# A change to a kernel

A Trainium2 kernel in raw Bass. Each change is traced through the code before it is run; then its result is given, and at the end why.

## The inputs

From the reference program:

~~~python
kernel_name = 'mk_decoder_postln_d1_seqx_r4_422b66'
~~~

The reference program's inputs, by name, type and shape:

~~~text
x: float32 [16, 128, 1024]
ctx_4096: float32 [16, 128, 1024]
L0_attn_W_in: float32 [4096, 1024]
L0_attn_conv_w: float32 [2048, 4]
L0_attn_conv_b: float32 [2048]
L0_attn_W_x: float32 [96, 2048]
L0_attn_W_dt: float32 [2048, 64]
L0_attn_b_dt: float32 [2048]
L0_attn_A_log: float32 [2048, 16]
L0_attn_D: float32 [2048]
L0_attn_W_out: float32 [1024, 2048]
L0_xattn_Wq: float32 [512, 128]
L0_xattn_Wk: float32 [512, 128]
L0_xattn_Wv: float32 [512, 128]
L0_xattn_Wo: float32 [128, 512]
L0_xattn_bo: float32 [128]
L0_xattn_g: float32 [1, 128, 1]
L0_ffn_router_w: float32 [4, 1024]
L0_ffn_A: float32 [4, 16, 1024]
L0_ffn_B: float32 [4, 1024, 16]
~~~

## The kernel

This version passes the check below. Parts that the changes do not touch are left out, as marked.

~~~python
from contextlib import ExitStack
import numpy as np
import concourse.bass as bass
from concourse import mybir
ALU = mybir.AluOpType
ACT = mybir.ActivationFunctionType
F32 = mybir.dt.float32
AX_X = mybir.AxisListType.X
LN_EXP_SET = "natural_log_exp_and_others"
P = 128
BATCH, SEQ, H = 16, 128, 1024
TOK = BATCH * SEQ
D_IN, N, R = 2048, 16, 64
DT = D_IN // P
KC = H // P
GB = 4
GT = GB * SEQ
NG = TOK // GT
QD = 4
NQ = DT // QD
NS = NG * NQ
TT = TOK // P
SS = R + 2 * N
# ... lines 24 to 31 left out
HALF = 512
LN_EPS, RMS_EPS = 1e-5, 1e-6
GATE_STEPS = 12
# ... lines 35 to 48 stand in the diff
def has_x(s):
    return 0 <= s and LEAD + QD * s < NG * DT
def job(s, name):
    kind, i = name[0], int(name[1])
    if kind == "X":
        return ("X", LEAD + QD * s + i) if has_x(s) else None
    if kind == "O":
        return ("O", 2 * QD * (s - 1) + i) if s > 0 else None
# ... lines 57 to 62 stand in the diff
        found += [j for j in (job(s, name) for name in ORDER[s % NQ]) if j]
        found += [("Y", QD * s + i) for i in range(QD)]
    return found + [("O", 2 * QD * (NS - 1) + c) for c in range(2 * QD)]
JOBS = jobs()
PLACE = {j: k for k, j in enumerate(JOBS)}
TILES = [j for j in JOBS if j[0] in "XZ"]
TILE = {j: w for w, j in enumerate(TILES)}
SEMS = """const_loaded taps_loaded pool_const zeroed rows_set a_exp a_neg da_zero
# ... lines 71 to 78 stand in the diff
q_mm q_max q_sub q_exp q_sum q_rec q_norm qt_mm qs_ok out_mm sq_ok
ssq_mm ssq_ln rnorm_ok y2a y2_ok l2_stats l2_aggr l2_eps l2_rstd x2_ok x2t_mm x2t_ok
ra_mm gate_step lg_neg gate_exp mg_ok mgt_mm mgt_ok delta_mm x3_add x3_ok""".split()
def program(nc, a, out):
    u_d = nc.dram_tensor("u_scratch", (DT, P, TOK), F32, kind="Internal").ap()
    b_d = nc.dram_tensor("b_scratch", (N, TOK), F32, kind="Internal").ap()
    x1_d = nc.dram_tensor("x1_scratch", (BATCH, P, H), F32, kind="Internal").ap()
    with ExitStack() as ctx:
        def sb(name, shape):
            return ctx.enter_context(nc.sbuf_tensor(name, shape, F32))
        S = {name: ctx.enter_context(nc.semaphore(name)) for name in SEMS}
# ... lines 90 to 96 stand in the diff
                return v
# ... lines 98 to 104 stand in the diff
        uq = [at(20480 + 2048 * i, QD, GT) for i in range(2)]
        dt = [at(24576 + 2048 * i, QD, GT) for i in range(2)]
        dtu = at(28672, QD, GT)
        zs = at(30720, QD, GT)
        acc = at(32768, GB, QD * P)
        yq = at(34816, QD, GT)
# ... lines 111 to 113 left out
        cv = [at(40960 + GT * i, GT) for i in range(3)]
        sgx = at(42496, GT)
        sgz = at(43008, GT)
        part = at(43520, 2, QD * P)
# ... lines 118 to 123 stand in the diff
        cT = at(3072, NT, P)
        ek = at(4096, OT, H)
        ekT = at(8192, NT, HID)
# ... lines 127 to 151 left out
        rbuf = sb("rbuf", [P, GB, H])
        wdt = sb("wdt", [P, QD * P])
        tsb = sb("tsb", [P, GT])
        taps = sb("taps", [P, DT, 5])
        a_sb = sb("a_sb", [P, DT, N])
        cg = sb("cg", [P, GB, N])
        dsk = sb("dsk", [P, DT])
        idle = sb("idle", [P, 1])
        ident = sb("ident", [P, P])
        mhalf = sb("mhalf", [P, GB])
        ss3 = sb("ss3", [P, 3, GB])
        st1 = sb("st1", [P, GB, 2, 6])
        mv1 = sb("mv1", [P, GB, 2])
# ... lines 165 to 170 left out
        def bank(i):
            return banks[i // 2][:, (i % 2) * HALF:(i % 2 + 1) * HALF]
        def home(kind, i):
            return bank(4 + PLACE[kind, i] % 4)
        def by_seq(ap):
            return ap.rearrange("p (b t) -> p b t", b=GB)
        def of_tok(g):
            return slice(g * GT, (g + 1) * GT)
# ... lines 179 to 182 left out
        def sync_weights(sp, kind, i, h):
# ... lines 184 to 186 left out
            elif w >= 2:
                before, last = TILES[w - 2]
                sp.wait_ge(S["x_mm" if before == "X" else "z_mm"], last + 1)
            dst = wr[w % 2][:, 4 * h:4 * h + 4, :].rearrange("p k m -> p (k m)")
# ... lines 191 to 194 left out
            sp.dma_start(dst, src).then_inc(S[f"w_loaded{2 * (w % 2) + h}"], 16)
# ... lines 196 to 199 left out
        def sync_xz(sp, g, h):
            after(sp, "z_mm", DT * g)
            sp.dma_start(xz[:, 4 * h:4 * h + 4, :], a["xT"][:, 4 * h:4 * h + 4, of_tok(g)])\
                .then_inc(S[f"xz_loaded{h}"], 16)
        def sync_xx(sp, g, h):
            if g > 1:
                sp.wait_ge(S["x_mm"], DT * g)
            sp.dma_start(xx[:, 4 * h:4 * h + 4, :], a["xT"][:, 4 * h:4 * h + 4, of_tok(g)])\
                .then_inc(S[f"xx_loaded{h}"], 16)
        def sync_store_u(sp, m):
            sp.wait_ge(S["u_ok"], m + 1)
            sp.dma_start(u_d[m % DT][:, of_tok(m // DT)], cv[m % 3]).then_inc(S[f"u_stored{m % 3}"], 16)
        def sync_u(sp, s):
            g, q = divmod(s, NQ)
            after(sp, "fin", QD * (s - 1))
# ... lines 215 to 217 left out
            sp.dma_start(uq[s % 2], u_d[QD * q:QD * (q + 1), :, of_tok(g)].rearrange("d p t -> p d t"))\
                .then_inc(S[f"u_loaded{s % 2}"], 16)
        def sync_wdt(sp, s):
            q = s % NQ
            if s == 0:
                sp.wait_ge(S["rows_set"], 1)
            after(sp, "dt_mm", QD * s)
            cols = slice(QD * P * q, QD * P * (q + 1))
            sp.dma_start(wdt[0:R, :], a["WdtT"][:, cols]).then_inc(S["wdt_loaded"], 16)
            sp.dma_start(wdt[96:97, :], a["b_dt"][:, cols]).then_inc(S["wdt_loaded"], 16)
        def sync_b(sp, s, j):
# ... lines 229 to 238 stand in the diff
            after(sp, "o_mm", 8 * (s - 1) + 4 * h)
            dst = wo
            if s == NS and h == 1:
                sp.wait_ge(S["z_mm"], NG * DT)
                sp.wait_ge(S["x_mm"], NG * DT)
                dst = wo_end
            sp.dma_start(dst, a["WoutT"][(s - 1) % NQ][:, :, HALF * h:HALF * (h + 1)])\
                .then_inc(S["wo_loaded"], 16)
        def sync_rows(sp, g):
            sp.wait_ge(S["bt_rows"], g + 1)
            sp.dma_start(b_d[:, of_tok(g)], tsb[R:R + N, :]).then_inc(S["b_stored"], 16)
        def sync_residual(sp, g):
            after(sp, "x1_stored", 16 * g)
            sp.dma_start(rbuf[:, :, :], a["x"][g]).then_inc(S["r_loaded"], 16)
        def sync_x1(sp, g):
            sp.wait_ge(S["ln_ok"], GB * (g + 1))
            sp.dma_start(x1_d[GB * g:GB * (g + 1)].rearrange("b p h -> p b h"), rbuf[:, :, :])\
                .then_inc(S["x1_stored"], 16)
        def sync_step(sp, s):
            g, q = divmod(s, NQ)
            more, mine = s + 1 < NS, has_x(s)
            Z = [QD * s + i for i in range(QD)]
# ... lines 261 to 267 stand in the diff
            sync_ahead(sp, "Z", Z[0], 1)
            if has_x(s - 1) or s == 0:
# ... lines 270 to 276 stand in the diff
                sync_ahead(sp, "Z", Z[1], 0)
# ... lines 278 to 314 stand in the diff
            sync_ahead(sp, "Z", Z[3], 0)
            sync_ahead(sp, "Z", Z[3], 1)
# ... lines 317 to 330 stand in the diff
            sp.wait_ge(S["x3_ok"], b + 1)
            sp.dma_start(out[bass.ds(b, 1)].rearrange("a p h -> (a p) h"), x3)\
                .then_inc(S["out_stored"], 16)
# ... lines 334 to 337 left out
        def sync_seq(sp, b, store=None, context=True):
# ... lines 339 to 355 left out
        def pe_tile(pe, kind, i, k):
# ... lines 357 to 365 left out
            last = nc.tensor.matmul(home(kind, i), wr[w % 2][:, k, :], x[:, k, :], start=(k == 0),
# ... lines 367 to 371 left out
        def pe_dt(pe, i):
            s = i // QD
            pe_room(pe, "D", i)
            pe.wait_ge(S["wdt_loaded"], 32 * (s + 1))
            pe.wait_ge(S["bt_rows"], s // NQ + 1)
            nc.tensor.matmul(home("D", i), wdt[:, (i % QD) * P:(i % QD + 1) * P], tsb[:, :],
                             start=True, stop=True).then_inc(S["dt_mm"], 1)
        def pe_out(pe, i, k):
            s, c = divmod(i, 8)
            h, b = divmod(c, GB)
            if k == 0:
                pe_room(pe, "O", i)
                pe.wait_ge(S["fin"], QD * (s + 1))
                pe.wait_ge(S["wo_loaded"], 16 * (2 * s + h + 1))
            w = wo_end if s == NS - 1 and h == 1 else wo
            last = nc.tensor.matmul(home("O", i), yq[:, k, b * P:(b + 1) * P], w[:, k, :],
# ... lines 388 to 390 left out
        def pe_ssm(pe, p):
            pe.wait_ge(S["u_ok"], 2 * p + 2)
            after(pe, "ss_added", p)
            if p == 0:
                pe.wait_ge(S["const_loaded"], C0)
            for b in range(GB):
                for m in (2 * p, 2 * p + 1):
                    last = nc.tensor.matmul(bank(2)[:, b * SS:(b + 1) * SS], cv[m % 3][:, b * P:(b + 1) * P],
                                            wxT[:, m % DT, :], start=(m == 2 * p), stop=(m == 2 * p + 1))
            last.then_inc(S["ss_mm"], 1)
        def pe_rows(pe, g):
            pe.wait_ge(S["ss_normed"], 3 * GB * (g + 1))
            for b in range(GB):
                last = nc.tensor.transpose(bank(2)[0:SS, b * P:(b + 1) * P], ssn[:, b, :], ident[:, :])
            last.then_inc(S["bt_mm"], 1)
        def pe_filler(pe, s, p):
            sizes = SIZES[s % NQ]
            lo, hi = sum(sizes[:p]), sum(sizes[:p + 1])
            start = 0
            for name in ORDER[s % NQ]:
                found = job(s, name)
                for k in range(STEPS[name[0]]):
                    if lo <= start + k < hi and found:
# ... lines 414 to 416 left out
                        elif kind == "O":
# ... lines 418 to 422 left out
        def pe_step(pe, s):
            g, q = divmod(s, NQ)
            for n in range(N):
                U = N * s + n
# ... lines 427 to 434 stand in the diff
                                                   ident[:, :])
                    last.then_inc(S["t_done"], 1)
                pe.wait_ge(S["scan_ok"], QD * (U + 1))
                if n == 2 and (has_x(s - 1) or s == 0):
                    pe.wait_ge(S["ss_added"], (LEAD + QD * s) // 2)
                if n == 5 and q == NQ - 1 and s + 1 < NS:
# ... lines 441 to 444 left out
                turn(1)
                pe_filler(pe, s, 2 * n)
# ... lines 447 to 468 stand in the diff
                pe.wait_ge(S["cn_loaded"], 16 * b + 16)
            else:
                pe.wait_ge(S["k_exp"], 4 * b + o)
            for h in range(2):
                last = nc.tensor.matmul(bank(2 + h), wk[:, o * P:(o + 1) * P],
                                        cn[:, h * HALF:(h + 1) * HALF], start=True, stop=True)
            last.then_inc(S["k_mm"], 1)
        def pe_keys_turn(pe, b, t):
# ... lines 477 to 479 left out
            elif t == 1:
# ... lines 481 to 483 left out
            dst = bank(4 + 2 * (t % 2))
            for o in range(OT):
                last = nc.tensor.transpose(dst[:, o * P:(o + 1) * P], ek[:, o, t * P:(t + 1) * P],
                                           ident[:, :])
            last.then_inc(S["et_mm"], 1)
        def pe_context(pe, b, ts):
# ... lines 490 to 492 left out
            for t in ts:
                last = nc.tensor.matmul(bank(6), cT[:, t, :], ekT[:, t, :], start=(t == 0),
# ... lines 495 to 497 left out
        def pe_values(pe, b):
            pe.wait_ge(S["g_ok"], b + 1)
            for h in range(HEADS):
                rows = slice(DH * (h % 2), DH * (h % 2 + 1))
                last = nc.tensor.matmul(bank(6)[rows, (h // 2) * P:(h // 2 + 1) * P],
                                        gT[:, h * DH:(h + 1) * DH], ph[:, h, :], start=True, stop=True)
            last.then_inc(S["mt_mm"], 1)
        def pe_query(pe, b, t):
# ... lines 506 to 508 left out
            nc.tensor.matmul(bank(t % 2), x1[:, t * P:(t + 1) * P], wq, start=True, stop=True)\
# ... lines 510 to 566 left out
        def pe_gated(pe, b):
            pe.wait_ge(S["mg_ok"], b + 1)
            nc.tensor.transpose(bank(7)[:, 0:P], mg, ident[:, :]).then_inc(S["mgt_mm"], 1)
# ... lines 570 to 581 left out
        def act_base(act, m):
# ... lines 583 to 588 left out
            nc.scalar.activation(cv[m % 3], home("X", m), ACT.Identity, bias=taps[:, d, 4:5],
                                 scale=taps[:, d, 3:4]).then_inc(S["conv_base"], 1)
        def act_x_exp(act, m):
            act.wait_ge(S["conv_done"], m + 1)
            after(act, "u_ok", m)
            nc.scalar.activation(sgx, cv[m % 3], ACT.Exp, scale=-1.0).then_inc(S["sx_exp"], 1)
# ... lines 595 to 597 left out
        def act_x_sig(act, m):
            act.wait_ge(S["sx_ln"], m + 1)
            nc.scalar.activation(sgx, sgx, ACT.Exp, scale=-1.0).then_inc(S["sx_ok"], 1)
        def act_z_copy(act, j):
            act.wait_ge(S["z_mm"], j + 1)
            after(act, "fin", j - QD + 1)
            nc.scalar.activation(zs[:, j % QD, :], home("Z", j), ACT.Copy).then_inc(S["z_copied"], 1)
        def act_z_exp(act, j):
            after(act, "z_ok", j)
            nc.scalar.activation(sgz, home("Z", j), ACT.Exp, scale=-1.0).then_inc(S["z_exp"], 1)
# ... lines 608 to 610 left out
        def act_z_sig(act, j):
            act.wait_ge(S["z_ln"], j + 1)
            nc.scalar.activation(sgz, sgz, ACT.Exp, scale=-1.0).then_inc(S["z_sig"], 1)
        def act_dt_abs(act, j):
            s = j // QD
            act.wait_ge(S["dt_mm"], j + 1)
            after(act, "dtu_ok", s - 1)
            nc.scalar.activation(dt[s % 2][:, j % QD, :], home("D", j), ACT.Abs).then_inc(S["dt_abs"], 1)
        def act_dt_exp(act, j):
            d = dt[j // QD % 2][:, j % QD, :]
            act.wait_ge(S["dt_abs"], j + 1)
            nc.scalar.activation(d, d, ACT.Exp, scale=-1.0).then_inc(S["dt_exp"], 1)
        def act_dt_ln(act, j):
            d = dt[j // QD % 2][:, j % QD, :]
            act.wait_ge(S["dt_exp"], j + 1)
            nc.scalar.activation(d, d, ACT.Ln, bias=1.0).then_inc(S["dt_ln"], 1)
        def act_ss_square(act, g):
            act.wait_ge(S["ss_added"], DT // 2 * (g + 1))
            after(act, "bt_mm", g)
            after(act, "cg_ok", g)
            nc.scalar.activation(ssn, ssacc, ACT.Square).then_inc(S["ss_square"], 1)
        def act_ss_norm(act, g, j):
            lo, hi = PROJ[j]
            act.wait_ge(S["ss_rstd"], g + 1)
            for b in range(GB):
                nc.scalar.activation(ssn[:, b, lo:hi], ssacc[:, b, lo:hi], ACT.Copy, scale=ss3[:, j, b:b + 1])\
                    .then_inc(S["ss_normed"], 1)
        def act_ss(act, g):
# ... lines 639 to 641 left out
            nc.scalar.activation(ss3[:, :, :], ss3[:, :, :], ACT.Exp, scale=-0.5).then_inc(S["ss_rstd"], 1)
        def act_ln_apply(act, g, t):
            act.wait_ge(S["ln_shift"], g + 1)
            nc.scalar.activation(rbuf[:, t, :], rbuf[:, t, :], ACT.Identity, bias=nm1[:, t:t + 1],
                                 scale=ve1[:, t:t + 1]).then_inc(S["ln_ok"], 1)
        def act_part(act, s, n):
            act.wait_ge(S["t_done"], QD * (N * s + n + 1))
            if n == 0:
                after(act, "yt_mm", QD * s)
                act.wait_ge(S["cg_ok"], s // NQ + 1)
                dst = acc[:, OWN, :]
            else:
                after(act, "sum_ok", (N - 1) * s + max(n - 2, 0))
# ... lines 655 to 660 stand in the diff
            Z, D = QD * s, QD * (s + 1)
            X = LEAD + QD * s
            e = 4 * n + slot
# ... lines 664 to 672 left out
            if e == 17:
                if q == NQ - 1 and more:
# ... lines 675 to 681 left out
            if q == 1 and g > 0 and e in (21, 22, 23, 27):
                act_ln_apply(act, g - 1, (21, 22, 23, 27).index(e))
# ... lines 684 to 689 left out
            if q < NQ - 1:
# ... lines 691 to 796 left out
        def act_step(act, s):
            q = s % NQ
            for n in range(N):
                U = N * s + n
                for i in range(QD):
                    if n == 0:
                        act.wait_ge(S["dt_ok"], QD * s + i + 1)
                    after(act, "scan_ok", QD * U + i - 1)
                    nc.scalar.activation(by_seq(bank(i % 2))[:, :, 1:SEQ],
                                         by_seq(dt[s % 2][:, i, :])[:, :, 1:SEQ], ACT.Exp,
# ... lines 807 to 812 stand in the diff
            if o == 0:
                act.wait_ge(S["et_mm"], 8 * b)
# ... lines 815 to 817 left out
        def act_sequence(act, b, keys, tail):
            for t in range(SLOTS):
                if t < 4:
                    for r in (2 * t, 2 * t + 1):
# ... lines 822 to 824 left out
                        nc.scalar.activation(ekT[:, r, :], bank(4 + 2 * (r % 2)), ACT.Copy)\
                            .then_inc(S["et_ok"], 1)
                if keys and t - 1 in KEY_SLOTS:
                    act_keys(act, b + 1, KEY_SLOTS.index(t - 1))
# ... lines 829 to 833 left out
                if t >= 3:
# ... lines 835 to 838 left out
                    nc.scalar.activation(qs[:, :, r * P:(r + 1) * P],
                                         bank(4).rearrange("p (o n) -> p o n", o=OT), ACT.Copy)\
                        .then_inc(S["qs_ok"], 1)
                if t == 7:
                    act.wait_ge(S["g_mm"], b + 1)
                    act.wait_ge(S["mt_mm"], b)
                    nc.scalar.activation(gT, bank(6), ACT.Copy).then_inc(S["g_ok"], 1)
                if tail and t in ACT_TAIL_LATE:
                    ACT_TAIL_LATE[t](act, b - 1)
        def act_attended(act, b, h):
# ... lines 849 to 854 left out
            nc.scalar.activation(sq[:, half], bank(5 + 2 * h), ACT.Square, bias=bov[:, 0:1])
            nc.scalar.activation(ob[:, half], bank(5 + 2 * h), ACT.Identity, bias=gb[:, 0:1],
                                 scale=gs[:, 0:1]).then_inc(S["sq_ok"], 1)
        def act_norm(act, b):
            act.wait_ge(S["y2a"], b)
            for h in range(2):
                act.wait_ge(S["ssq_mm"], 2 * b + h + 1)
                nc.scalar.activation(rnorm[:, h * HALF:(h + 1) * HALF], bank(5 + 2 * h), ACT.Ln)\
                    .then_inc(S["ssq_ln"], 1)
            act.wait_ge(S["ssq_ln"], 2 * b + 2)
            nc.scalar.activation(rnorm, rnorm, ACT.Exp, scale=-0.5).then_inc(S["rnorm_ok"], 1)
        def act_x2_turned(act, b):
            for h in range(2):
# ... lines 868 to 870 left out
                nc.scalar.activation(x2T[:, 4 * h:4 * h + 4, :],
                                     bank(5 + 2 * h).rearrange("p (k t) -> p k t", k=4), ACT.Copy)\
# ... lines 873 to 876 left out
        def act_gated_turned(act, b):
            act.wait_ge(S["mgt_mm"], b + 1)
            nc.scalar.activation(mgT, bank(7)[:, 0:P], ACT.Copy).then_inc(S["mgt_ok"], 1)
# ... lines 880 to 886 left out
        def pool_rstd(pool, g):
            pool.wait_ge(S["ln_eps"], g + 1)
            nc.gpsimd.tensor_tensor(ve1[:, :], ve1[:, :], mhalf[:, 0:GB], ALU.pow).then_inc(S["ln_rstd"], 1)
        def pool_sums(pool, s, n):
            if n == 0:
                return
            pool.wait_ge(S["part_ok"], N * s + n + 1)
# ... lines 894 to 899 stand in the diff
        def pool_z(pool, j):
            v = zs[:, j % QD, :]
            pool.wait_ge(S["z_sig"], j + 1)
            nc.gpsimd.tensor_tensor(v, v, sgz, ALU.mult).then_inc(S["z_ok"], 1)
        def pool_step(pool, s):
            g, q = divmod(s, NQ)
            mine, mined = has_x(s), has_x(s - 1)
            Z, X = QD * s, LEAD + QD * s
            pool.wait_ge(S["dt_ok"], QD * (s + 1))
            pool.wait_ge(S[f"u_loaded{s % 2}"], 16 * (s // 2 + 1))
            after(pool, "bm_ok", N * s)
            nc.gpsimd.tensor_tensor(dtu, dt[s % 2], uq[s % 2], ALU.mult).then_inc(S["dtu_ok"], 1)
            pool.wait_ge(S["dtu_ok"], s + 1)
            for n in range(N):
# ... lines 914 to 919 stand in the diff
                    pool_u(pool, X - 2)
                if n == 3 and (mined or s == 0):
                    pool_u(pool, X - 1)
                if n == 6:
                    pool_z(pool, Z)
                if n == (8 if q < NQ - 1 else 11):
                    pool_z(pool, Z + 1)
                if n == 10 and mine:
                    pool_u(pool, X)
                if n == (12 if q < NQ - 1 else 14):
# ... lines 930 to 941 stand in the diff
        def pool_sequence(pool, b, tail):
            for t in range(NT):
                pool.wait_ge(S["q_rec"], 8 * b + t + 1)
                v = qe[:, t, :].rearrange("p (h d) -> p h d", h=HEADS)
                nc.gpsimd.tensor_tensor(v, v, qr[:, t % 2, :][:, :, None].broadcast_to([P, HEADS, DH]),
                                        ALU.mult).then_inc(S["q_norm"], 1)
# ... lines 948 to 955 left out
        def dve_taps(dve, m):
            dve.wait_ge(S["conv_base"], m + 1)
            c = by_seq(cv[m % 3])
            for sh in range(1, 4):
                if sh > 1:
                    dve.wait_ge(S["conv_tap"], 2 * m + sh - 1)
                last = nc.vector.scalar_tensor_tensor(
                    c[:, :, sh:SEQ], by_seq(home("X", m))[:, :, 0:SEQ - sh], taps[:, m % DT, 3 - sh:4 - sh],
                    c[:, :, sh:SEQ], ALU.mult, ALU.add)
                last.then_inc(S["conv_tap" if sh < 3 else "conv_done"], 1)
        def dve_ss_add(dve, p):
            v = ssacc.rearrange("p b s -> p (b s)")
            dve.wait_ge(S["ss_mm"], p + 1)
            if p % (DT // 2) == 0:
                last = nc.vector.tensor_copy(v, bank(2)[:, 0:GB * SS])
            else:
                dve.wait_ge(S["ss_added"], p)
                last = nc.vector.tensor_tensor(v, v, bank(2)[:, 0:GB * SS], ALU.add)
            last.then_inc(S["ss_added"], 1)
        def dve_ss_stats(dve, g):
            dve.wait_ge(S["ss_square"], g + 1)
            for j, (lo, hi) in enumerate(PROJ):
                nc.vector.tensor_reduce(ss3[:, j, :], ssn[:, :, lo:hi], AX_X, ALU.add)\
                    .then_inc(S["ss_sum"], 1)
            dve.wait_ge(S["ss_sum"], 3 * (g + 1))
            nc.vector.tensor_scalar(ss3[:, 0, :], ss3[:, 0, :], 1.0 / R, RMS_EPS, ALU.mult, ALU.add)\
                .then_inc(S["ss_mean"], 1)
            nc.vector.tensor_scalar(ss3[:, 1:3, :], ss3[:, 1:3, :], 1.0 / N, RMS_EPS, ALU.mult, ALU.add)\
                .then_inc(S["ss_mean"], 1)
        def dve_rows(dve, g):
            dve.wait_ge(S["bt_mm"], g + 1)
            after(dve, "dt_mm", DT * g)
            after(dve, "b_stored", 16 * g)
            nc.vector.tensor_copy(tsb[0:SS, :], bank(2)[0:SS, :]).then_inc(S["bt_rows"], 1)
        def dve_dt(dve, j):
            d = dt[j // QD % 2][:, j % QD, :]
            dve.wait_ge(S["dt_ln"], j + 1)
            nc.vector.scalar_tensor_tensor(d, home("D", j), 0.0, d, ALU.max, ALU.add)\
                .then_inc(S["dt_ok"], 1)
        def dve_scan(dve, U, i):
            if i == 0:
                dve.wait_ge(S["bm_ok"], U + 1)
            dve.wait_ge(S["exp_ok"], QD * U + i + 1)
            h = hb[U % 4][:, i * GT:(i + 1) * GT]
# ... lines 1000 to 1015 stand in the diff
        def dve_out(dve, s, c):
            i = 8 * (s - 1) + c
            h, b = divmod(c, GB)
            v = rbuf[:, b, h * HALF:(h + 1) * HALF]
            if c == 0 and (s - 1) % NQ == 0:
                dve.wait_ge(S["r_loaded"], 16 * ((s - 1) // NQ + 1))
            dve.wait_ge(S["o_mm"], i + 1)
            after(dve, "r_added", 8 * (s - 1))
            nc.vector.tensor_tensor(v, home("O", i), v, ALU.add).then_inc(S["r_added"], 1)
        def dve_ln_stats(dve, g):
            dve.wait_ge(S["r_added"], 8 * NQ * (g + 1))
            for t in range(GB):
# ... lines 1028 to 1032 left out
            for t in range(GB):
# ... lines 1034 to 1036 left out
            nc.vector.tensor_scalar(ve1[:, :], mv1[:, :, 1:2].rearrange("p a b -> p (a b)"), LN_EPS, None,
                                    ALU.add).then_inc(S["ln_eps"], 1)
        def dve_ln_shift(dve, g):
            dve.wait_ge(S["ln_rstd"], g + 1)
            nc.vector.scalar_tensor_tensor(nm1[:, :], mv1[:, :, 0:1].rearrange("p a b -> p (a b)"), -1.0,
                                           ve1[:, :], ALU.mult, ALU.mult).then_inc(S["ln_shift"], 1)
        def dve_between(dve, s, n):
            g, q = divmod(s, NQ)
            more, mine, mined = s + 1 < NS, has_x(s), has_x(s - 1)
            D, X = QD * (s + 1), LEAD + QD * s
            late = q == NQ - 1
# ... lines 1048 to 1070 left out
            if s > 0:
                for c in range(7):
                    if n == ((3, 4, 4, 5) if late else (7, 8, 9, 9))[c] if c < 4 else n == (14, 15, 15)[c - 4]:
# ... lines 1074 to 1087 stand in the diff
                dve_between(dve, s, n)
            if s > 0:
                dve_out(dve, s, 7)
            def skip(i):
                dve.wait_ge(S["yt_mm"], QD * s + i + 1)
                d = QD * (s % NQ) + i
                y = home("Y", QD * s + i)
                nc.vector.scalar_tensor_tensor(y, uq[s % 2][:, i, :], dsk[:, d:d + 1], y, ALU.mult, ALU.add)\
                    .then_inc(S["fin1"], 1)
            after(dve, "o_mm", 8 * s)
            skip(0)
            for i in range(QD):
# ... lines 1100 to 1102 left out
                dve.wait_ge(S["fin1"], QD * s + i + 1)
                nc.vector.tensor_tensor(yq[:, i, :], home("Y", QD * s + i), zs[:, i, :], ALU.mult)\
                    .then_inc(S["fin"], 1)
        def dve_keys(dve, b, o):
# ... lines 1107 to 1111 left out
            nc.vector.tensor_scalar(nkm[:, o:o + 1], km[:, o:o + 1], -1.0, None, ALU.mult)\
                .then_inc(S["k_neg"], 1)
        def dve_keys_scale(dve, b):
# ... lines 1115 to 1117 left out
            nc.vector.tensor_scalar(rk[:, :], rk[:, :], DH ** -0.5, None, ALU.mult).then_inc(S["rk2"], 1)
        def dve_values(dve, b):
# ... lines 1120 to 1122 left out
            nc.vector.tensor_tensor(mt, bank(6).rearrange("p (o c) -> p o c", o=OT),
                                    rk[:, :][:, :, None].broadcast_to([P, OT, P]), ALU.mult)\
                .then_inc(S["mt_ok"], 1)
        def dve_sequence(dve, b, keys, tail):
            def start(t):
                ps = bank(t % 2).rearrange("p (h d) -> p h d", h=HEADS)
# ... lines 1129 to 1136 left out
            def denominator(t):
                dve.wait_ge(S["q_exp"], 8 * b + t + 1)
                nc.vector.tensor_reduce(qz[:, t % 2, :], qe[:, t, :].rearrange("p (h d) -> p h d", h=HEADS),
                                        AX_X, ALU.add).then_inc(S["q_sum"], 1)
# ... lines 1141 to 1172 left out
        def dve_second_sum(dve, b):
            dve.wait_ge(S["rnorm_ok"], b + 1)
            dve.wait_ge(S["sq_ok"], 2 * b + 2)
            nc.vector.scalar_tensor_tensor(ob, rnorm, 1e12, ob, ALU.min, ALU.mult).then_inc(S["y2a"], 1)
# ... lines 1177 to 1179 left out
            nc.vector.tensor_tensor(x2, ob, xres, ALU.add).then_inc(S["y2_ok"], 1)
# ... lines 1181 to 1184 left out
        def dve_gates(dve, b):
# ... lines 1186 to 1196 left out
            nc.vector.tensor_scalar(nlm[:, :], nlm[:, :], -1.0, None, ALU.mult).then_inc(S["lg_neg"], 1)
# ... lines 1198 to 1213 left out
        def dve_third_sum(dve, b):
            dve.wait_ge(S["out_stored"], 16 * b + ONE)
            for h in range(2):
                half = slice(h * HALF, (h + 1) * HALF)
                dve.wait_ge(S["delta_mm"], 2 * b + h + 1)
                nc.vector.tensor_tensor(x3[:, half], bank(5 + 2 * h), x2[:, half], ALU.add)\
# ... lines 1220 to 1232 left out
        def _(sp):
# ... lines 1234 to 1242 left out
            for dst, name in consts0:
                sp.dma_start(dst, a[name]).then_inc(S["const_loaded"], 16)
            for m in range(LEAD):
# ... lines 1246 to 1252 left out
                    sync_u(sp, 0)
                if m == 10:
                    sync_residual(sp, 0)
# ... lines 1256 to 1265 stand in the diff
            sync_wo(sp, NS, 1)
            sp.wait_ge(S["fin"], QD * NS)
            sp.wait_ge(S["x1_stored"], 16 * (NG - 1))
            for dst, name in consts2:
                sp.dma_start(dst, a[name]).then_inc(S["p2_const"], 16)
# ... lines 1271 to 1282 left out
        def _(pe):
# ... lines 1284 to 1298 left out
            for s in range(NS):
                pe_step(pe, s)
            for c in range(4):
                for k in range(QD):
                    pe_out(pe, 8 * (NS - 1) + c, k)
# ... lines 1304 to 1315 left out
            pe.wait_ge(S["r_added"], 8 * NS)
# ... lines 1317 to 1323 left out
        def _(act):
# ... lines 1325 to 1344 left out
            for s in range(NS):
                act_step(act, s)
            for n in (N - 2, N - 1):
                act_part(act, NS - 1, n)
# ... lines 1349 to 1352 left out
            for t in range(GB):
# ... lines 1354 to 1360 left out
        def _(pool):
            nc.gpsimd.memset(ident[:, :], 0.0)
# ... lines 1363 to 1371 left out
            nc.gpsimd.affine_select(out=ident[:, :], in_=ident[:, :], compare_op=ALU.not_equal, fill=1.0,
# ... lines 1373 to 1375 left out
                pool_u(pool, m)
            for s in range(NS):
                pool_step(pool, s)
# ... lines 1379 to 1384 stand in the diff
            pool_rstd(pool, NG - 1)
            with nc.gpsimd.Fori(1, BATCH) as b:
                pool_sequence(pool, b, tail=True)
# ... lines 1388 to 1390 left out
        def _(dve):
# ... lines 1392 to 1394 left out
            for i in range(2):
                last = nc.vector.memset(by_seq(bank(i))[:, :, 0:1], 0.0)
            last.then_inc(S["da_zero"], 1)
            for m in range(LEAD):
                dve_taps(dve, m)
                if m == 1:
                    dve.wait_ge(S["a_exp"], 1)
                    nc.vector.tensor_scalar(a_sb[:, :, :], a_sb[:, :, :], -1.0, None, ALU.mult)\
# ... lines 1403 to 1413 left out
            for s in range(NS):
                dve_step(dve, s)
            for c in range(4):
                dve_out(dve, NS, c)
# ... lines 1418 to 1423 left out
            nc.vector.tensor_scalar(gs[:, :], bov[:, 1:2], float(np.sqrt(SEQ)), None, ALU.mult)\
                .then_inc(S["gs_ok"], 1)
            dve.wait_ge(S["gs_ok"], 1)
            nc.vector.tensor_tensor(gb[:, :], gs[:, :], bov[:, 0:1], ALU.mult).then_inc(S["gs_ok"], 1)
# ... lines 1428 to 1484 left out
~~~

## The check

Each version is built for the chip and then run in the instruction-level simulator with its race detector on. The run must end, and the outputs must be finite and agree with the reference within bounds. A version can fail by a data race, a semaphore race, a deadlock, NaN or inf, wrong values, a read of memory that it has not written, or a refusal by the build. The simulator fills memory that was never written with NaN and refuses most reads of bytes that still belong to an earlier tile.

## Change 1, to the kernel above

~~~diff
--- before.py
+++ after.py
@@ -35,14 +35,17 @@
 PROJ = ((0, R), (R, R + N), (R + N, SS))
 OWN = GB - 1
 ONE = 1
+SPLIT = OWN - 1
+SHARED = (0, 3, 6, 9, 12)
+KEPT = OWN * N - len(SHARED)
 LEAD = 5 * QD
 ORDER = ["Z0 X0 Z1 D0 X1 D1 Z2 D2 O0 O1 O2 O3 D3 X2 Z3 X3 O4 O5 O6 O7".split()] * (NQ - 1) + \
     ["Z0 X0 O0 O1 O2 O3 D0 Z1 D1 X1 D2 Z2 D3 X2 Z3 X3 O4 O5 O6 O7".split()]
 STEPS = {"Z": KC, "X": KC, "O": QD, "D": 1}
-EVEN = [(7, 3), (2, 2), (2, 3), (3, 4), (2, 3), (4, 4), (3, 3), (3, 3), (3, 3), (3, 4), (3, 3), (3, 3), (2, 3), (2, 3),
-        (4, 4), (3, 3)]
-LATE = [(7, 3), (2, 2), (2, 3), (4, 4), (3, 3), (3, 3), (3, 3), (2, 3), (4, 4), (2, 3), (3, 3), (3, 4), (2, 3), (2, 3),
-        (4, 4), (3, 3)]
+EVEN = [(6, 3), (2, 2), (2, 3), (3, 4), (2, 3), (4, 4), (2, 3), (3, 4), (3, 3), (3, 3), (3, 3), (3, 4), (2, 3), (2, 3),
+        (4, 4), (3, 4)]
+LATE = [(6, 3), (2, 2), (3, 3), (3, 4), (3, 3), (3, 3), (2, 3), (2, 3), (4, 4), (2, 3), (3, 3), (3, 4), (2, 3), (3, 3),
+        (4, 4), (3, 4)]
 SIZES = [sum(EVEN, ())] * (NQ - 1) + [sum(LATE, ())]
 SPACE = 100
 FREED = {"X": "conv_done", "Z": "z_exp", "O": "r_added", "D": "dt_ok", "Y": "fin"}
@@ -57,6 +60,10 @@
     if kind == "D":
         return ("D", QD * (s + 1) + i) if s + 1 < NS else None
     return kind, QD * s + i
+def kept(s, n, b):
+    return KEPT * s + OWN * n - sum(v < n for v in SHARED) + b + 1 - (b == SPLIT and n in SHARED)
+def shared(s, n):
+    return len(SHARED) * s + sum(v <= n for v in SHARED)
 def jobs():
     found = [("X", m) for m in range(LEAD)] + [("D", i) for i in range(QD)]
     for s in range(NS):
@@ -71,8 +78,8 @@
 xz_loaded0 xz_loaded1 xx_loaded0 xx_loaded1 w_loaded0 w_loaded1 w_loaded2 w_loaded3 w_half
 x_mm conv_base conv_tap conv_done sx_exp sx_ln sx_ok u_ok u_stored0 u_stored1 u_stored2
 ss_mm ss_added ss_square ss_sum ss_mean ss_ln ss_rstd ss_normed bt_mm bt_rows b_stored
-wdt_loaded wo_loaded u_loaded0 u_loaded1 r_loaded brep_loaded0 brep_loaded1 brep_loaded2 brep_loaded3
-dt_mm dt_abs dt_exp dt_ln dt_ok dtu_ok cg_ok exp_ok bm_ok scan_ok t_done acc_ok part_ok sum_ok yt_mm fin1 fin
+wdt_loaded wo_loaded u_loaded0 u_loaded1 r_loaded brep_loaded0 brep_loaded1 brep_loaded2
+dt_mm dt_abs dt_exp dt_ln dt_ok dtu_ok cg_ok exp_ok bm_ok scan_ok t_done acc_ok part_ok sum_ok part2_ok sum2_ok yt_mm fin1 fin
 z_mm z_copied z_exp z_ln z_sig z_ok o_mm r_added ln_stats ln_aggr ln_eps ln_rstd ln_shift ln_ok x1_stored
 p2_const ones_set ph_mm ph_ok gs_ok cn_loaded ct_loaded x1_loaded xres_loaded out_stored
 k_mm k_max k_neg k_exp et_mm et_ok g_mm g_ok rk1 rk2 mt_mm mt_ok
@@ -90,7 +97,7 @@
         def after(eng, name, count):
             if count > 0:
                 eng.wait_ge(S[name], count)
-        arena = sb("arena", [P, 46848])
+        arena = sb("arena", [P, 47360])
         def at(off, *dims):
             v = arena[:, off:off + int(np.prod(dims))]
             if len(dims) == 1:
@@ -98,7 +105,8 @@
             names = "abcd"[:len(dims)]
             return v.rearrange("p (%s) -> p %s" % (" ".join(names), " ".join(names)),
                                **dict(zip(names[1:], dims[1:])))
-        brep = [at(1024 * i, 2, GT) for i in range(4)]
+        brep = [at(1024 * i, 2, GT) for i in range(3)]
+        part2 = at(3072, 2, QD * P)
         hb = [at(4096 + 2048 * i, QD * GT) for i in range(4)]
         xz = at(12288, KC, GT)
         xx = at(16384, KC, GT)
@@ -118,6 +126,7 @@
         wxT = at(44544, DT, SS)
         ssacc = at(46080, GB, SS)
         ssn = at(46464, GB, SS)
+        acc2 = at(46848, QD * P)
         x1 = at(0, H)
         xres = at(1024, H)
         cn = at(2048, H)
@@ -229,10 +238,11 @@
             if s == NS:
                 return
             g = s // NQ
-            after(sp, "bm_ok", N * s + 2 * j + 2 - 8)
+            after(sp, "bm_ok", N * s + 2 * j + 2 - 6)
             sp.wait_ge(S["b_stored"], 16 * (g + 1))
-            sp.dma_start(brep[j % 4], b_d[2 * j:2 * j + 2, of_tok(g)].partition_broadcast(P))\
-                .then_inc(S[f"brep_loaded{j % 4}"], 16)
+            r = (N // 2 * s + j) % 3
+            sp.dma_start(brep[r], b_d[2 * j:2 * j + 2, of_tok(g)].partition_broadcast(P))\
+                .then_inc(S[f"brep_loaded{r}"], 16)
         def sync_wo(sp, s, h):
             if s == 0:
                 return
@@ -261,7 +271,7 @@
             X = [LEAD + QD * s + i for i in range(QD)]
             sync_wo(sp, s, 0)
             sync_ahead(sp, "Z", Z[0], 0)
-            sync_b(sp, s, 5)
+            sync_b(sp, s, 4)
             if more:
                 sync_u(sp, s + 1)
                 sync_wdt(sp, s + 1)
@@ -270,7 +280,7 @@
                 sync_store_u(sp, LEAD + QD * s - 1)
             if mine:
                 sync_ahead(sp, "X", X[0], 0)
-            sync_b(sp, s, 6)
+            sync_b(sp, s, 5)
             if mine:
                 sync_ahead(sp, "X", X[0], 1)
             if q < NQ - 1:
@@ -278,37 +288,37 @@
                 sync_ahead(sp, "Z", Z[1], 1)
                 if q == 1 and g > 0:
                     sync_x1(sp, g - 1)
-                sync_b(sp, s, 7)
+                sync_b(sp, s, 6)
                 if mine:
                     sync_ahead(sp, "X", X[1], 0)
                     sync_ahead(sp, "X", X[1], 1)
                 if q == 1 and g > 0:
                     sync_residual(sp, g)
                 sync_ahead(sp, "Z", Z[2], 0)
-                sync_b(sp, s + 1, 0)
+                sync_b(sp, s, 7)
                 sync_ahead(sp, "Z", Z[2], 1)
                 if mine:
                     sync_store_u(sp, X[0])
-                sync_b(sp, s + 1, 1)
+                sync_b(sp, s + 1, 0)
                 sync_wo(sp, s, 1)
             else:
                 if more:
                     sync_rows(sp, g + 1)
-                sync_b(sp, s, 7)
+                sync_b(sp, s, 6)
                 sync_wo(sp, s, 1)
                 sync_ahead(sp, "Z", Z[1], 0)
-                sync_b(sp, s + 1, 0)
+                sync_b(sp, s, 7)
                 sync_ahead(sp, "Z", Z[1], 1)
                 if mine:
                     sync_ahead(sp, "X", X[1], 0)
                     sync_ahead(sp, "X", X[1], 1)
                     sync_store_u(sp, X[0])
-                sync_b(sp, s + 1, 1)
+                sync_b(sp, s + 1, 0)
                 sync_ahead(sp, "Z", Z[2], 0)
                 sync_ahead(sp, "Z", Z[2], 1)
             if mine:
                 sync_ahead(sp, "X", X[2], 0)
-            sync_b(sp, s + 1, 2)
+            sync_b(sp, s + 1, 1)
             if mine:
                 sync_store_u(sp, X[1])
                 sync_ahead(sp, "X", X[2], 1)
@@ -317,14 +327,14 @@
             if q == NQ - 1 and more:
                 sync_xz(sp, g + 1, 0)
                 sync_xz(sp, g + 1, 1)
-            sync_b(sp, s + 1, 3)
+            sync_b(sp, s + 1, 2)
             if mine:
                 sync_ahead(sp, "X", X[3], 0)
                 sync_ahead(sp, "X", X[3], 1)
                 if (X[3] + 1) % DT == 0 and X[3] + 1 < NG * DT:
                     sync_xx(sp, (X[3] + 1) // DT, 0)
                     sync_xx(sp, (X[3] + 1) // DT, 1)
-            sync_b(sp, s + 1, 4)
+            sync_b(sp, s + 1, 3)
             if mine:
                 sync_store_u(sp, X[2])
         def sync_store(sp, b):
@@ -427,8 +437,12 @@
                 def turn(b):
                     if b == 1:
                         after(pe, "part_ok", U)
-                    else:
-                        after(pe, "acc_ok", OWN * U + (0, 0, 1, 2)[b])
+                    elif b > 1:
+                        pe.wait_ge(S["acc_ok"], kept(s, n, b - 2))
+                    elif U and (n - 1) % N in SHARED:
+                        pe.wait_ge(S["part2_ok"], shared((U - 1) // N, (U - 1) % N))
+                    elif U:
+                        pe.wait_ge(S["acc_ok"], kept((U - 1) // N, (U - 1) % N, SPLIT))
                     for i in range(QD):
                         last = nc.tensor.transpose(bank(2 + b % 2)[:, i * P:(i + 1) * P],
                                                    hb[n % 4][:, i * GT + b * P:i * GT + (b + 1) * P],
@@ -447,22 +461,27 @@
                 turn(2)
                 turn(3)
                 if n == 1 and (has_x(s - 1) or s == 0):
-                    pe.wait_ge(S["acc_ok"], OWN * (U + 1))
+                    pe.wait_ge(S["acc_ok"], kept(s, n, SPLIT))
                     pe_ssm(pe, (LEAD + QD * s) // 2 - 1)
                 if n == 4 and q == NQ - 1 and s + 1 < NS:
-                    pe.wait_ge(S["acc_ok"], OWN * (U + 1))
+                    pe.wait_ge(S["acc_ok"], kept(s, n, SPLIT))
                     pe_rows(pe, g + 1)
                 if n == 11 and has_x(s):
-                    pe.wait_ge(S["acc_ok"], OWN * (U + 1))
+                    pe.wait_ge(S["acc_ok"], kept(s, n, SPLIT))
                     pe_ssm(pe, (LEAD + QD * s) // 2)
                 pe_filler(pe, s, 2 * n + 1)
-            pe.wait_ge(S["acc_ok"], OWN * N * (s + 1))
+            pe.wait_ge(S["acc_ok"], KEPT * (s + 1))
             pe.wait_ge(S["sum_ok"], (N - 1) * (s + 1))
+            pe.wait_ge(S["sum2_ok"], (len(SHARED) - 1) * (s + 1))
             for i in range(QD):
                 pe_room(pe, "Y", QD * s + i)
-                for b in range(GB):
-                    last = nc.tensor.transpose(home("Y", QD * s + i)[:, b * P:(b + 1) * P],
-                                               acc[:, b, i * P:(i + 1) * P], ident[:, :])
+                y = home("Y", QD * s + i)
+                for b in (0, 1, OWN):
+                    nc.tensor.transpose(y[:, b * P:(b + 1) * P], acc[:, b, i * P:(i + 1) * P], ident[:, :])
+                nc.tensor.matmul(y[:, SPLIT * P:OWN * P], acc[:, SPLIT, i * P:(i + 1) * P], ident[:, :],
+                                 start=True, stop=False)
+                last = nc.tensor.matmul(y[:, SPLIT * P:OWN * P], acc2[:, i * P:(i + 1) * P], ident[:, :],
+                                        start=False, stop=True)
                 last.then_inc(S["yt_mm"], 1)
         def pe_keys(pe, b, o):
             if o == 0:
@@ -655,6 +674,18 @@
                 dst = part[:, n % 2, :]
             nc.scalar.activation(dst, bank(3), ACT.Identity, scale=cg[:, OWN, n:n + 1])\
                 .then_inc(S["part_ok"], 1)
+        def act_part2(act, s, n):
+            k = SHARED.index(n)
+            act.wait_ge(S["t_done"], QD * (N * s + n) + SPLIT + 1)
+            if k == 0:
+                after(act, "yt_mm", QD * s)
+                act.wait_ge(S["cg_ok"], s // NQ + 1)
+                dst = acc2
+            else:
+                after(act, "sum2_ok", (len(SHARED) - 1) * s + k - 2)
+                dst = part2[:, k % 2, :]
+            nc.scalar.activation(dst, bank(2), ACT.Identity, scale=cg[:, SPLIT, n:n + 1])\
+                .then_inc(S["part2_ok"], 1)
         def act_between(act, s, n, slot):
             g, q = divmod(s, NQ)
             more, mine, mined = s + 1 < NS, has_x(s), has_x(s - 1)
@@ -807,6 +838,8 @@
                                          scale=a_sb[:, QD * q + i, n:n + 1]).then_inc(S["exp_ok"], 1)
                     act_between(act, s, n, i)
                 if U >= 2:
+                    if (U - 2) % N in SHARED:
+                        act_part2(act, (U - 2) // N, (U - 2) % N)
                     act_part(act, (U - 2) // N, (U - 2) % N)
         def act_keys(act, b, o):
             act.wait_ge(S["k_neg"], 4 * b + o + 1)
@@ -894,6 +927,13 @@
             after(pool, "sum_ok", (N - 1) * s + n - 1)
             v = acc[:, OWN, :]
             nc.gpsimd.tensor_tensor(v, v, part[:, n % 2, :], ALU.add).then_inc(S["sum_ok"], 1)
+        def pool_sums2(pool, s, n):
+            k = SHARED.index(n)
+            if k == 0:
+                return
+            pool.wait_ge(S["part2_ok"], shared(s, n))
+            after(pool, "sum2_ok", (len(SHARED) - 1) * s + k - 1)
+            nc.gpsimd.tensor_tensor(acc2, acc2, part2[:, k % 2, :], ALU.add).then_inc(S["sum2_ok"], 1)
         def pool_u(pool, m):
             pool.wait_ge(S["sx_ok"], m + 1)
             nc.gpsimd.tensor_tensor(cv[m % 3], cv[m % 3], sgx, ALU.mult).then_inc(S["u_ok"], 1)
@@ -914,6 +954,8 @@
                 U = N * s + n
                 if U >= 4:
                     pool_sums(pool, (U - 4) // N, (U - 4) % N)
+                    if (U - 4) % N in SHARED:
+                        pool_sums2(pool, (U - 4) // N, (U - 4) % N)
                 if n == 1 and s > 0:
                     pool_z(pool, Z - 1)
                 if n == 1 and mined:
@@ -930,12 +972,13 @@
                     pool_z(pool, Z + 2)
                 if n == 13 and mine:
                     pool_u(pool, X + 1)
+                pair = U // 2
                 if n % 2 == 0:
-                    pool.wait_ge(S[f"brep_loaded{n // 2 % 4}"], 16 * (2 * s + n // 8 + 1))
+                    pool.wait_ge(S[f"brep_loaded{pair % 3}"], 16 * (pair // 3 + 1))
                 after(pool, "t_done", QD * (U - 3))
                 nc.gpsimd.tensor_tensor(
                     hb[n % 4].rearrange("p (i t) -> p i t", i=QD), dtu,
-                    brep[n // 2 % 4][:, n % 2:n % 2 + 1, :].broadcast_to([P, QD, GT]), ALU.mult)\
+                    brep[pair % 3][:, n % 2:n % 2 + 1, :].broadcast_to([P, QD, GT]), ALU.mult)\
                     .then_inc(S["bm_ok"], 1)
                 if q == 1 and g > 0 and n == 5:
                     pool_rstd(pool, g - 1)
@@ -1000,16 +1043,17 @@
             nc.vector.tensor_tensor_scan(h, bank(i % 2), h, 0.0, ALU.mult, ALU.add)\
                 .then_inc(S["scan_ok"], 1)
         def dve_acc(dve, s, n, b):
-            k = OWN * (N * s + n) + b
+            fresh = n == (1 if b == SPLIT else 0)
             dve.wait_ge(S["t_done"], QD * (N * s + n) + b + 1)
             c = cg[:, b, n:n + 1]
-            if n == 0:
-                if b == 0:
-                    after(dve, "yt_mm", QD * s)
-                    dve.wait_ge(S["cg_ok"], s // NQ + 1)
+            if n == 0 and b == 0:
+                after(dve, "yt_mm", QD * s)
+                dve.wait_ge(S["cg_ok"], s // NQ + 1)
+            if fresh:
                 last = nc.vector.tensor_scalar(acc[:, b, :], bank(2 + b % 2), c, None, ALU.mult)
             else:
-                dve.wait_ge(S["acc_ok"], k - OWN + 1)
+                before = n - 2 if b == SPLIT and n - 1 in SHARED else n - 1
+                dve.wait_ge(S["acc_ok"], kept(s, before, b))
                 last = nc.vector.scalar_tensor_tensor(acc[:, b, :], bank(2 + b % 2), c, acc[:, b, :],
                                                       ALU.mult, ALU.add)
             last.then_inc(S["acc_ok"], 1)
@@ -1074,14 +1118,16 @@
                         dve_out(dve, s, c)
         def dve_step(dve, s):
             if s % NQ == 0:
-                after(dve, "acc_ok", OWN * N * s)
+                after(dve, "acc_ok", KEPT * s)
                 after(dve, "part_ok", N * s)
+                after(dve, "part2_ok", len(SHARED) * s)
                 nc.vector.tensor_copy(cg[:, :, :], ssn[:, :, R + N:SS]).then_inc(S["cg_ok"], 1)
             for n in range(N):
                 U = N * s + n
                 for part in range(2):
                     for b in range(2 * part, min(2 * part + 2, OWN)):
-                        dve_acc(dve, s, n, b)
+                        if b != SPLIT or n not in SHARED:
+                            dve_acc(dve, s, n, b)
                     if U + 2 < N * NS:
                         for i in (2 * part, 2 * part + 1):
                             dve_scan(dve, U + 2, i)
@@ -1256,10 +1302,10 @@
                 if m >= 2:
                     sync_store_u(sp, m - 2)
             sync_rows(sp, 0)
-            for j in range(4):
+            for j in range(3):
                 sync_b(sp, 0, j)
             sync_store_u(sp, LEAD - 2)
-            sync_b(sp, 0, 4)
+            sync_b(sp, 0, 3)
             for s in range(NS):
                 sync_step(sp, s)
             sync_wo(sp, NS, 0)
@@ -1379,6 +1425,8 @@
             pool_z(pool, QD * NS - 1)
             for n in range(N - 4, N):
                 pool_sums(pool, NS - 1, n)
+                if n in SHARED:
+                    pool_sums2(pool, NS - 1, n)
             pool.wait_ge(S["fin"], QD * NS)
             nc.gpsimd.memset(ones, 1.0).then_inc(S["ones_set"], 1)
             pool_sequence(pool, 0, tail=False)
~~~

### Trace

1. The hunks in order.
 - Constants: SPLIT=2, SHARED=(0,3,6,9,12), KEPT=3·16−5=43; new filler SIZES.
 - `kept`, `shared`: count helpers.
 - SEMS: `brep_loaded3` goes, `part2_ok` and `sum2_ok` come.
 - Arena grows 46848 to 47360; brep has three slots, `part2` takes 3072..4095, `acc2` 46848..47359.
 - `sync_b`: ring of three; calls moved one j later.
 - `pe_step`: waits for banks 2 and 3; the Y tile sums acc and acc2 by matmul.
 - `act_part2`, `pool_sums2`: new work on bank 2, part2, acc2.
 - `pool_step`: brep by `pair`; `dve_acc`, `dve_step`: b=2 skipped for shared n.
 - Prologue and tail: three plus one sync_b calls; pool tail.

2. Space: 512 floats are 2048 bytes per partition. Arena is 189440 bytes. Printed others: rbuf 16384, wdt 2048, tsb 2048, taps 320, a_sb 1024, cg 256, ident 512, dsk 64, small ones under 400. Sum about 212.5 thousand; the limit is about 212,800. In detail: 189440+16384=205824; +2048+2048=209920; +320=210240; +1024=211264; +256=211520; dsk 64=211584; idle 4; ident 512=212100; mhalf 16, ss3 48, st1 4·2·6·4=192, mv1 32: 212388. Lines 165 to 170 are left out (nm1, ve1 at 16 each, and others); about 440 bytes remain. Whether it fits depends on small hidden tensors; printed lines do not exceed the limit. If the 16 KiB scratch is not reserved there is more room. Not proven to fail.

3. SIZES totals: STEPS sum Z 4·8, X 4·8, O 8·4, D 4 = 100. EVEN new: 9+4+5+7+5+8+5+7+6+6+6+7+5+5+8+7: 9,13,18,25,30,38,43,50,56,62,68,75,80,85,93,100. LATE: 9,4→13,6→19,7→26,6→32,6→38,5→43,5→48,8→56,5→61,6→67,7→74,5→79,6→85,8→93,7→100. Both cover every step.

4. Does `kept` number DVE's increments? Order per n: b=0,1,2. At s=0,n=0: increments b0→1, b1→2; b2 skipped. kept(0,0,0)=0+0−0+1=1; kept(0,0,1)=2; kept(0,0,2)=3−1=2, the last before it. n=1: base 3−1=2; values 3,4,5. n=3: base 9−1=8; b0 9, b1 10, split 10. n=15: 45−5+3=43. Correct; the next step starts at 43+1.

5. Bank use per U: turn(0) and turn(2) on bank 2, turns 1 and 3 on bank 3. turn(0) of U must follow turn(2) of U−1's reader: ACT if n−1 shared (`part2_ok >= shared(...)`), else `acc_ok` kept SPLIT. For n=1: (n−1)%N=0 in SHARED, wait shared(0,0)=1. For n=0 of s=1: 15 not shared, kept(0,15,2)=43. turn(2): kept(s,n,0), the b=0 read of bank 2. turn(3): kept(s,n,1). turn(1): part_ok U, unchanged.

6. pe_ssm writes bank 2 at n=1, 11; pe_rows at n=4. None of 1, 4, 11 is shared, so kept(s,n,SPLIT) is the true DVE read of the split tile. After pe_ssm at n=1, turn(0) at n=2 waits for ss_added, printed. At n=11, the n=12 guard is in the left-out region around lines 441 to 444, unmodified. Is bank 2 also hit by DVE's ss_add while ACT reads bank 2? ss_add runs at n=1 or 11 after ss_mm, which followed kept(1,SPLIT)≥5, and turn(0) of n=1 had waited part2_ok for n=0. ACT's next read of bank 2 is at n=3, after t_done of later turns, which wait ss_added. Separated.

7. DVE and ACT on banks 2 and 3 at once: during ACT's bank 2 read of turn(2), DVE reads turn(0) only of the next U, behind part2_ok. ACT reads bank 3 in act_part as before.

8. t_done counts: QD per U; turn b is QD·U+b+1. act_part2 waits QD·(N s+n)+3: turn(2). Right.

9. Deadlock: ACT issues part2 for U−2 at the end of iteration U, following exps for... exp U needs scan_ok up to QD·U+i−1; DVE scans U+2 in iteration U, so scans for U come in dve iteration U−2. ACT iteration U's exps need scan_ok QD·U+2 or so, done in DVE iteration U−2 after dve_acc(U−2) b=0,1 (part 0), then the scans; in part 1 b=2 comes first if kept. dve_acc(U−2,b=0) needs t_done of turn(0) U−2, which needs part2_ok for U−3, issued by ACT at the end of iteration U−1. That precedes. Then DVE(U−2) b=1 needs turn(1), needing part_ok U−2, that is part for U−3, ACT iteration U−1, already required. ACT part2(U−2) needs turn(2) U−2, needing kept(b=0). No cycle: PE's turn(0..3) wait for scan_ok QD(U'+1) of their own U'. Good. Last U: act tail runs act_part for n=14, 15, neither shared, so no part2 missed; U=13+... the loop covers up to n=13.

10. act_part2 dst: k≥1 writes part2[k%2], waits sum2_ok 4s+k−2. Pool sum for k gives the increment 4s+k. part2[k%2] last used by k−2, whose sum is 4s+k−2. For k=1: 4s−1, the previous step's k=3, which used slot 1: sum value 4(s−1)+3=4s−1. k=2: 4s, previous k=4 slot 0: right. k=0 writes acc2 after yt_mm QD·s, all reads. Pool k waits part2_ok shared(s,n)=5s+k+1, and sum2 4s+k−1. For k=1 the wait also covers acc2's first write. ACT program order numbers part2_ok.

11. Does pool_sums2 for n=12 run? At U−4 =12, in the loop's next U=16, or the tail's range 12..15: yes, 12 shared. For s<NS−1 it runs at next step n=0, after `after(pool, "bm_ok", N*s)` and dt_ok. PE's Y wait at the step's end needs sum2_ok 4(s+1), from pool's step s+1 n=0, as sum_ok's does for n=12..15 at n=0..3. Does pool reach n=3 of step s+1 before Y? `after(t_done, QD(U−3))` at n=3 needs t_done of U−4... 4·16(s+1): all of step s. Sum n=15 at s+1 n=3 is the same ordering already, later than sum2.

12. acc[SPLIT] first write: fresh at n=1 with tensor_scalar, with no yt_mm wait of its own; DVE waited yt_mm at n=0 b=0, earlier on DVE. `before` for n=2: n−1=1 not shared → 1, kept 5. n=4: 3 shared → 2. n=13: 12 → 11. n=1 fresh. n=2 waits kept(s,1,2)=5. Fine. SHARED gaps suffice.

13. dve_step's cg copy at s%4==0 waits KEPT·s, N·s, 5·s: all readers, including act_part2. ACT part2 waits cg_ok only at k=0, later ones follow on ACT after it.

14. brep ring: P=8s+j, slot P%3. Load needs bm_ok N·s+2j+2−6 = 2(P−3)+2: the earlier pair's two reads. Pool waits 16(P//3+1). Prologue loads j=0..3; P=3 waits bm_ok 2, whereas pool needs dtu first and sync_u(0) is issued earlier at a line before m==10. The step issues j 4..7, then s+1's 0..3; sequence is complete in both branches. Earlier `sync_b(0,4)` waited bm_ok 2 in the same place, so the prologue blocks on the same count. In-step waits: position formerly j=5 waited 4; now j=4 waits 10−6=4. The `bm_ok` counts are the same throughout before the last step. Two loads on one slot are separated by the bm_ok wait, itself behind the first load.

15. Phase 2: x1..cn occupy 0..3071 and cT 3072.. now overlies part2. Loads into cT: left-out lines; formerly brep[3], last read by bm_ok. If cT or its DMA is issued after `sp.wait_ge(S["fin"], QD*NS)`, fin follows yt_mm, which follows sum2_ok all: part2's last read is behind it. The consts2 loads sit after fin too.

16. The Y matmuls: fp32, start=True then start=False on columns 256..383 of a bank. The transposes for b=0,1,3 go first; per the Trainium skill's PSUM page a first_mm clears bits over the bank, not data, so their data stays; the second matmul finds its columns' bits set and accumulates. Between i no interleaving into that bank. `acc.T @ I` gives acc transposed, as transpose does; fp32 identity is exact enough. Last matmul increments yt_mm; matmuls complete in program order. An earlier transpose value is not accumulated upon.

17. PE reading acc2 waits sum2_ok, whose k=4 chain implies part2's k=0. ACT's k=0 of s+1 waits yt_mm 4(s+1); it is issued at the end of iteration n=2 of s+1, and act_part n=0 has the same wait, so no new hold.

18. Weighing: the riskiest access is PE's turn(0) overwriting bank 2 under ACT's read; `pe.wait_ge(S["part2_ok"], shared(...))` closes it. Space is within hundreds of bytes by a sum with hidden terms. The forecast is a pass.

Verdict before the run: it passes the check (chance of passing: 84 in 100).

### Result

The version passed the check. It also gave the right result on a Trainium2 chip.

## Why change 1 passed

A near version deadlocked:

~~~text
DeadlockException: Deadlock detected!
simulate(): machine quiescent with 17 timeline(s) still parked — deadlock:
  core 0 I-10330: parked on SemWait { wait: SyncWait { sync_type: semaphore, id: 162, ant_name: Some("sum2_ok"), wait_mode: sem_ge_imm, wait_value: Some(64), wait_reg: None }, receive_overhead_ns: 12 }
  core 0 I-1308: parked on SemWait { wait: SyncWait { sync_type: semaphore, id: 172, ant_name: Some("o_mm"), wait_mode: sem_ge_imm, wait_value: Some(124), wait_reg: None }, receive_overhead_ns: 0 }
[cut]
~~~

From that version to this one:

~~~diff
--- before.py
+++ after.py
@@ -1426,4 +1426,6 @@
             for n in range(N - 4, N):
                 pool_sums(pool, NS - 1, n)
+                if n in SHARED:
+                    pool_sums2(pool, NS - 1, n)
             pool.wait_ge(S["fin"], QD * NS)
             nc.gpsimd.memset(ones, 1.0).then_inc(S["ones_set"], 1)
~~~

The accumulation that was easiest to lose is the last shared one. Inside its loop Pool sums with a lag of four, `pool_sums2(pool, (U - 4) // N, (U - 4) % N)`. NS is 16, so U ends at 255 and the loop reaches only step 15, n=11. The shared n=12 of step 15 is left to the tail, where `if n in SHARED:` with `pool_sums2(pool, NS - 1, n)` covers n=12 to 15.

Each step adds four to `sum2_ok` (k=0 adds none), so the total is 64, exactly what PE's `pe.wait_ge(S["sum2_ok"], (len(SHARED) - 1) * (s + 1))` asks at s=15.

The near version lacks those two tail lines. Its count stops at 63, and the message shows an instruction parked on `sum2_ok` at 64. Another is parked on `o_mm` at 124, which is 8·15+4, the value `sync_wo(sp, NS, 1)` waits for; PE never reaches the output matmuls that would raise it. Pool is likely held at `pool.wait_ge(S["fin"], QD * NS)`, though the cut message does not show it.

The deciding rule comes from the code: a wait is met only if the increments issued reach its value. The message confirms it.

The trace in hindsight. Step 11 decided it: it asked whether n=12 of the last step is summed and found it in the tail range 12 to 15; the near version has that tail loop but lacks the `pool_sums2` call in it. Recounted: 43 `acc_ok`, 5 `part2_ok` and 4 `sum2_ok` per step agree with the waits. Step 2 left space open, with about 440 bytes under about 212,800 by its sum; the build's acceptance settles that. Steps 6 and 15 rested partly on left-out lines: the guard before turn(0) at n=12, and the loads into `cT`. The simulator pass and the correct chip result showed no fault there.

To carry over. When a change adds a lagged accumulation with its own semaphore, count its increments through the loop and the drain after it, and compare the final total with the last wait on that semaphore.
